# A change to a kernel

A Trainium2 kernel in raw Bass. Each change is traced through the code before it is run; then its result is given, and at the end why.

## The kernel

This version passes the check below. Parts that the changes do not touch are left out, as marked.

~~~python
from contextlib import ExitStack
import concourse.bass as bass
from concourse import mybir
F32 = mybir.dt.float32
BF16 = mybir.dt.bfloat16
F16 = mybir.dt.float16
U32 = mybir.dt.uint32
ALU = mybir.AluOpType
ACT = mybir.ActivationFunctionType
AX = mybir.AxisListType
# ... lines 11 to 16 stand in the diff
    B, T, D = x.shape
    H = w_std.shape[0]
    R = 8
    DH = D // H
    DS = DH - R
    KC = D // P
    E = gate_w.shape[1]
    INTER = w_gate.shape[2]
    I2 = INTER - P
    CAP = 2 * (B * T * 8 // E)
    assert T == P and H == 16 and DH == 32 and KC == 4 and E == 32 and INTER == 192
    nb, ne = NB or B, NE or E
    THRESH = 0.1
    QSCALE = float(DH) ** -0.5
# ... lines 31 to 36 stand in the diff
    slot_d = nc.dram_tensor("slot_scratch", [SLOTS + P, 2], U32, kind="Internal").ap()
    with ExitStack() as whole:
        def sem(name):
            return whole.enter_context(nc.semaphore(name))
        def sbw(name, shape, dt=F32):
            return whole.enter_context(nc.sbuf_tensor(name, shape, dt))
        ps = whole.enter_context(nc.psum_tensor("ps", [P, 8, 512], F32))
        counts = sbw("counts", [P, E], U32)
        with ExitStack() as ctx:
            def sb(name, shape, dt=F32):
                return ctx.enter_context(nc.sbuf_tensor(name, shape, dt))
            ident = sb("ident", [P, P])
# ... lines 49 to 79 left out
            gw = sb("gw", [P, KC, E])
# ... lines 81 to 108 left out
            on = sb("on", [P, D])
# ... lines 110 to 148 left out
            er = sb("er", [P, E])
            top = sb("top", [P, 8])
            er2 = sb("er2", [P, E])
            sel = sb("sel", [P, E])
            selb = sb("selb", [P, E], BF16)
            selacc = sb("selacc", [P, E], BF16)
            s8 = sb("s8", [P, 1])
            r8 = sb("r8", [P, 1])
            wsel = sb("wsel", [P, E])
            slot1 = sb("slot1", [P, E])
            trash = sb("trash", [P, 1])
            tok_f = sb("tok_f", [P, 1])
# ... lines 161 to 166 stand in the diff
            junk = sb("junk", [P, E])
            pair = sb("pair", [P, 8, 2], U32)
            cntf = sb("cntf", [P, E])
            zero = sb("zero", [P, 2 * D])
            wa_loaded = sem("wa_loaded")
# ... lines 172 to 176 left out
            dve_step = sem("dve_step")
            pool_step = sem("pool_step")
# ... lines 179 to 267 left out
            blank = pr[:, :, :, :].rearrange("p a b t -> p (a b t)")[:, 0:2 * SLOTS // P].bitcast(U32)
# ... lines 269 to 271 left out
            def _(sp):
# ... lines 273 to 280 left out
                for k in range(KC):
                    for j, (c0, l0) in enumerate([(0, v_end), (q_end, ql_end)]):
                        sp.dma_start(wqk[:, k, j, :, 0:DS],
                                     wa_v[:, k, c0:c0 + H * DS].rearrange("p (h d) -> p h d", h=H)).then_inc(wa_loaded, 16)
# ... lines 285 to 290 left out
                for t_ in (acc_d, z_d):
                    sp.dma_start(t_[TOK:TOK + GROUP, :].rearrange("(p a) d -> p (a d)", p=P), zero[:, :])\
                      .then_inc(scratch_set, 16)
                sp.dma_start(slot_d[0:SLOTS, :].rearrange("(p s) c -> p (s c)", p=P), blank)\
# ... lines 295 to 297 left out
                for a, (W_, c0) in enumerate([(Wi, 0), (Wf, 32)]):
                    v_ = W_.rearrange("(j k p) n -> p j k n", j=3, p=P)
                    for k in range(KC):
                        sp.dma_start(wg[:, 0, k, c0:c0 + H], v_[:, 0, k, :]).then_inc(wg_loaded, 16)
                        sp.dma_start(wg[:, 1, k, c0:c0 + H], v_[:, 1, k, :]).then_inc(wg_loaded, 16)
# ... lines 303 to 307 left out
                def load(i):
                    sp.wait_ge(x_free, 1)
                    sp.sem_inc(x_free, -1)
                    sp.dma_start(xt[:, :], x[bass.ds(i, 1)].rearrange("a p d -> p (a d)")).then_inc(x_loaded, 16)
                    sp.wait_ge(ct_free, 1)
                    sp.sem_inc(ct_free, -1)
                    sp.dma_start(ct[:, :], ctx_in[bass.ds(i, 1)].rearrange("a p d -> p (a d)")).then_inc(ctx_loaded, 16)
                def store(i):
                    sp.wait_ge(x3_go, 1)
                    sp.sem_inc(x3_go, -1)
                    sp.dma_start(acc_d[bass.ds(i * P, P), :], x3[:, :]).then_inc(x3_stored, 16)
                with sp.Fori(1, nb) as i:
                    load(i)
# ... lines 321 to 327 left out
            def _(pool):
                pool.memset(wg[:, :, :, :], 0.0).then_inc(masks_ready, 1)
                pool.memset(ident[:, :], 0.0)
# ... lines 331 to 339 left out
                pool.memset(bd[:, :, :, :], 0.0).then_inc(pool_step, 1)
                pool.wait_ge(pool_step, 1)
                pool.sem_inc(pool_step, -1)
                pool.memset(ar[0:H, :], 1.0)
                pool.affine_select(out=ident[:, :], in_=ident[:, :], compare_op=ALU.not_equal, fill=1.0, base=0,
                                   pattern=[[-1, P]], channel_multiplier=1)
                pool.affine_select(out=identb[:, :], in_=zerob[:, 0, :], compare_op=ALU.not_equal, fill=1.0, base=0,
                                   pattern=[[-1, P]], channel_multiplier=1)
                pool.affine_select(out=ustrict[:, :], in_=zerob[:, 0, :], compare_op=ALU.is_ge, fill=1.0, base=0,
                                   pattern=[[-1, P]], channel_multiplier=1)
                pool.affine_select(out=mask_ts[:, :, :], in_=zerob[:, :, :], compare_op=ALU.is_ge, fill=NEG, base=0,
                                   pattern=[[0, 4], [-1, P]], channel_multiplier=1)
                pool.affine_select(out=mask_st[:, :, :], in_=zerob[:, :, :], compare_op=ALU.is_ge, fill=NEG, base=0,
                                   pattern=[[0, 4], [1, P]], channel_multiplier=-1)
                pool.affine_select(out=ind[:, :, :], in_=ind[:, :, :], compare_op=ALU.not_equal, fill=1.0, base=0,
                                   pattern=[[-1, 4], [-4, 4]], channel_multiplier=1).then_inc(pool_step, 1)
                pool.wait_ge(pool_step, 1)
                pool.sem_inc(pool_step, -1)
                pool.affine_select(out=bd[32:32 + H, :, :, :], in_=bd[32:32 + H, :, :, :],
                                   compare_op=ALU.not_equal, fill=1.0, base=0,
                                   pattern=[[-1, 4], [-4, 4], [0, T]], channel_multiplier=1).then_inc(pool_step, 1)
                pool.wait_ge(pool_step, 1)
                pool.sem_inc(pool_step, -1)
                pool.iota(steps[:, :], pattern=[[1, T]], base=0, channel_multiplier=0,
                          allow_small_or_imprecise_dtypes=True).then_inc(pool_step, 1)
                pool.wait_ge(pool_step, 1)
                pool.sem_inc(pool_step, -1)
                pool.memset(zero[:, :], 0.0)
# ... lines 368 to 381 stand in the diff
                pool.sem_inc(x3_stored, 16)
                pool.sem_inc(zn_stored, 16)
                pool.sem_inc(pairs_free, 1)
                pool.sem_inc(cd_ctx_free, 1)
                pool.sem_inc(const_ready, 3)
                def a3():
                    pool.wait_ge(e_ready, 1)
                    pool.sem_inc(e_ready, -1)
                    pool.tensor_tensor(gg[:, :, :], gam[:, :, :], ex[:, :, :], ALU.mult).then_inc(g_ready, 1)
                    pool.tensor_tensor(cc[:, :, :], zc[:, :, :], ex[:, :, :], ALU.mult).then_inc(c_ready, 1)
# ... lines 392 to 399 left out
                def c2():
                    pool.wait_ge(m_ready, 1)
                    pool.sem_inc(m_ready, -1)
                    pool.tensor_tensor(bd[0:H, :, :, :].rearrange("h r c t -> h (r c) t"),
                                       ind[:, :, :].rearrange("h r c -> h (r c)").unsqueeze(2).to_broadcast([H, 16, T]),
                                       ncmx[:, :].unsqueeze(1).to_broadcast([H, 16, T]), ALU.mult).then_inc(bd_ready, 1)
                def c5():
                    pool.wait_ge(hn_ready, 1)
                    pool.sem_inc(hn_ready, -1)
                    pool.tensor_tensor(hw[:, :], hn[:, :, :].rearrange("p h d -> p (h d)"), lnsc[:, :], ALU.mult).then_inc(pool_step, 1)
                    pool.wait_ge(pool_step, 1)
                    pool.sem_inc(pool_step, -1)
                    pool.wait_ge(x3_stored, 16)
                    pool.sem_inc(x3_stored, -16)
                    pool.tensor_tensor(x3[:, :], x2[:, :], hw[:, :], ALU.add).then_inc(x3_ready, 1)
                def d1():
                    pool.wait_ge(pairs_ready, 1)
                    pool.sem_inc(pairs_ready, -1)
                    for k in range(8):
                        pool.indirect_dma_start(out=slot_d[:, :], out_offset=bass.IndirectOffsetOnAxis(ap=slots[:, k:k + 1], axis=0),
                                                in_=pair[:, k, :], in_offset=None).then_inc(pairs_stored, 16)
# ... lines 421 to 429 left out
                with pool.Fori(1, nb) as i:
# ... lines 431 to 443 left out
            def _(act):
# ... lines 445 to 450 left out
                for k in range(KC):
                    act.activation(gam[:, k, :], steps[:, :], ACT.Exp, scale=nwpos[:, k:k + 1])
# ... lines 453 to 459 left out
                act.activation(srl[:, 2:4, :], srl[:, 0:2, :], ACT.Exp, scale=0.5).then_inc(srs_ready, 1)
                def rstd_of(n, eps):
# ... lines 462 to 466 left out
                    act.activation(rstd[n][:, :], lnv[n][:, :], ACT.Exp, scale=-0.5).then_inc((rs0, rs1, rs2, rs3)[n], 1)
                def a1():
                    rstd_of(0, eps5)
                def a2():
# ... lines 471 to 476 left out
                    act.activation(vT[:, :, :].rearrange("p k t -> p (k t)"), ps[:, 1, :], ACT.Copy).then_inc(vT_ready, 1)
                def a4():
                    rstd_of(1, eps5)
                def a5():
                    act.wait_ge(xnT_ps, 1)
                    act.sem_inc(xnT_ps, -1)
                    act.activation(xnT[:, :, :].rearrange("p k t -> p (k t)"), ps[:, 3, :], ACT.Copy).then_inc(xnT_ready, 1)
                    act.wait_ge(k_ps, 1)
                    act.sem_inc(k_ps, -1)
                    act.activation(ks[:, :, :].rearrange("p k t -> p (k t)"), ps[:, 1, :], ACT.Copy).then_inc(k_ready, 1)
                    act.wait_ge(v_ps, 1)
                    act.sem_inc(v_ps, -1)
                    act.activation(vs[:, :], ps[:, 2, :], ACT.Copy).then_inc(v_ready, 1)
# ... lines 490 to 497 left out
                def pT_copy(r):
# ... lines 499 to 501 left out
                    act.activation(pT[:, r, :, :].rearrange("p c t -> p (c t)"), ps[:, bank, :], ACT.Copy)\
# ... lines 503 to 510 left out
                def a7():
                    act.wait_ge(oT_ps, 1)
                    act.sem_inc(oT_ps, -1)
                    act.activation(oT[:, :, :].rearrange("p k t -> p (k t)"), ps[:, 0, :], ACT.Copy).then_inc(oT_ready, 1)
                def c1():
# ... lines 516 to 518 left out
                    act.activation(qT[:, :, :].rearrange("p k t -> p (k t)"), ps[:, 4, :], ACT.Copy).then_inc(qT_ready, 1)
                def c2():
# ... lines 521 to 529 left out
                    act.activation(fe[:, :], fa[:, :], ACT.Exp, scale=-1.0).then_inc(act_step, 1)
# ... lines 531 to 535 left out
                    act.activation(efm[:, :], fm[:, :], ACT.Exp, scale=-1.0).then_inc(efm_ready, 1)
# ... lines 537 to 542 left out
                def c5():
# ... lines 544 to 548 left out
                    act.activation(hlv[:, :], hvar[:, :], ACT.Ln, scale=1.0 / DH, bias=eps6[:, :]).then_inc(act_step, 1)
                    act.wait_ge(act_step, 1)
                    act.sem_inc(act_step, -1)
                    act.activation(hrs[:, :], hlv[:, :], ACT.Exp, scale=-0.5).then_inc(hrs_ready, 1)
                def d1(i):
# ... lines 554 to 556 left out
                    act.activation(zT[:, :, :].rearrange("p k t -> p (k t)"), ps[:, 6, :], ACT.Copy).then_inc(zT_ready, 1)
                    act.dma_start(z_d[bass.ds(i * P, P), :], zn[:, :]).then_inc(zn_stored, 16)
                    act.wait_ge(nmx_ready, 1)
                    act.sem_inc(nmx_ready, -1)
                    act.activation(er[:, :], ps[:, 7, 0:E], ACT.Exp, bias=nmx[:, :]).then_inc(er_ready, 1)
# ... lines 562 to 567 left out
                with act.Fori(1, nb) as i:
# ... lines 569 to 585 left out
            def _(pe):
                pe.wait_ge(const_ready, 1)
                pe.sem_inc(const_ready, -1)
                def turn(bank, src, signal):
                    for c in range(4):
                        m = pe.transpose(ps[:, bank, c * P:(c + 1) * P], src(c), ident[:, :])
                    m.then_inc(signal, 1)
# ... lines 593 to 750 left out
            def _(dve):
# ... lines 752 to 809 left out
                for k in range(KC):
# ... lines 811 to 829 left out
                    dve.tensor_scalar(wqk[:, k, 0, :, :], wqk[:, k, 0, :, :], QSCALE, None, ALU.mult).then_inc(dve_step, 1)
# ... lines 831 to 834 left out
                for a, c0 in enumerate((0, 32)):
                    dve.tensor_tensor(wg[:, 1, :, c0:c0 + H], wg[:, 1, :, c0:c0 + H],
                                      cm[:, a, 0, 0:KC * H].rearrange("p (k n) -> p k n", k=KC), ALU.add).then_inc(dve_step, 1)
# ... lines 838 to 840 left out
                def norm(n, src, dst, signal):
# ... lines 842 to 847 left out
                    dve.tensor_scalar(dst, src, mv[n][:, 0:1], rstd[n][:, 0:1], ALU.subtract, ALU.mult).then_inc(signal, 1)
# ... lines 849 to 854 left out
                def a3():
# ... lines 856 to 859 left out
                    dve.tensor_tensor(gv[:, :, :], gg[:, :, :], vT[:, :, :], ALU.mult).then_inc(dve_step, 1)
# ... lines 861 to 864 left out
                    dve.tensor_tensor(cv[:, :, :], cc[:, :, :], vT[:, :, :], ALU.mult).then_inc(ctx_used, 1)
                    dve.tensor_tensor_scan(flat(sq_), flat(dtab), flat(gg), 0.0, ALU.mult, ALU.add)
                    dve.tensor_tensor_scan(flat(sp_), flat(dtab), flat(gv), 0.0, ALU.mult, ALU.add).then_inc(dve_step, 1)
                    dve.wait_ge(dve_step, 1)
                    dve.sem_inc(dve_step, -1)
                    dve.tensor_tensor(cc[:, :, 1:T], cc[:, :, 1:T], sq_[:, :, 0:T - 1], ALU.add)
                    dve.tensor_tensor(cv[:, :, 1:T], cv[:, :, 1:T], sp_[:, :, 0:T - 1], ALU.add).then_inc(dve_step, 1)
# ... lines 872 to 876 left out
                    dve.tensor_tensor(yy[:, :, :], cv[:, :, :], rden[:, :, :], ALU.mult).then_inc(y_ready, 1)
                def a4():
                    dve.wait_ge(yT_ps, 1)
                    dve.sem_inc(yT_ps, -1)
                    dve.tensor_tensor(x1[:, :], xt[:, :], ps[:, 2, :], ALU.add).then_inc(dve_step, 1)
# ... lines 882 to 907 left out
                def a7():
# ... lines 909 to 913 left out
                    dve.tensor_tensor(on[:, :].rearrange("p (c r d) -> p r c d", c=4, r=4),
                                      ps[:, 2, :].rearrange("p (c r d) -> p r c d", c=4, r=4),
                                      rinv[:, :, :].unsqueeze(3).to_broadcast([P, 4, 4, DH]), ALU.mult).then_inc(on_ready, 1)
                    dve.wait_ge(att_ps, 1)
                    dve.sem_inc(att_ps, -1)
                    dve.tensor_tensor(x2[:, :], x1[:, :], ps[:, 1, :], ALU.add).then_inc(dve_step, 1)
# ... lines 920 to 923 left out
                def c2():
                    dve.wait_ge(lf_parts, 1)
                    dve.sem_inc(lf_parts, -1)
                    dve.scalar_tensor_tensor(lf[:, :], fg[:, :], 0.0, fl[:, :], ALU.min, ALU.subtract).then_inc(dve_step, 1)
                    dve.wait_ge(dve_step, 1)
                    dve.sem_inc(dve_step, -1)
                    dve.tensor_tensor_scan(cum[:, :], onesf[0:H, :], lf[:, :], 0.0, ALU.mult, ALU.add).then_inc(dve_step, 1)
                    dve.wait_ge(dve_step, 1)
                    dve.sem_inc(dve_step, -1)
                    dve.tensor_tensor(ar[32:32 + H, :], ig[:, :], cum[:, :], ALU.subtract).then_inc(dve_step, 1)
                    dve.wait_ge(dve_step, 1)
                    dve.sem_inc(dve_step, -1)
                    dve.tensor_tensor_scan(cmx[:, :], onesf[32:32 + H, :], ar[32:32 + H, :], -3.0e38, ALU.mult, ALU.max).then_inc(dve_step, 1)
                    dve.wait_ge(dve_step, 1)
                    dve.sem_inc(dve_step, -1)
                    dve.tensor_scalar(ncmx[:, :], cmx[:, :], -1.0, None, ALU.mult).then_inc(m_ready, 1)
                    dve.tensor_tensor(fm[:, :], cum[:, :], cmx[:, :], ALU.add).then_inc(dve_step, 1)
# ... lines 941 to 943 left out
                def c3():
# ... lines 945 to 947 left out
                    for r in range(4):
# ... lines 949 to 952 left out
                        dve.scalar_tensor_tensor(cm[:, r, :, :].rearrange("p c t -> p (c t)"), ps[:, (5, 7)[r % 2], :], QSCALE,
                                                 dm[:, r, :, :].rearrange("p c t -> p (c t)"), ALU.mult, ALU.mult)\
# ... lines 955 to 957 left out
                def c5():
# ... lines 959 to 963 left out
                    dve.scalar_tensor_tensor(half[0], raw[:, :, :, DH], -1.0, half[2], ALU.mult, ALU.max).then_inc(dve_step, 1)
# ... lines 965 to 969 left out
                    dve.tensor_scalar(nrm[:, :], nrm2[:, :], 1e-6, None, ALU.add).then_inc(dve_step, 1)
# ... lines 971 to 975 left out
                    dve.tensor_tensor(hh[:, :, :].rearrange("p (b h) d -> p b h d", b=2), raw[:, :, :, 0:DH],
                                      rn[:, :].rearrange("p (b h) -> p b h", b=2).unsqueeze(3).to_broadcast([P, 2, 8, DH]),
                                      ALU.mult).then_inc(dve_step, 1)
                    dve.wait_ge(dve_step, 1)
                    dve.sem_inc(dve_step, -1)
                    dve.tensor_reduce(hmu[:, :], hh[:, :, :], AX.X, ALU.add).then_inc(dve_step, 1)
                    dve.wait_ge(dve_step, 1)
                    dve.sem_inc(dve_step, -1)
                    dve.tensor_scalar(hmu2[:, :], hmu[:, :], 1.0 / DH, None, ALU.mult).then_inc(dve_step, 1)
                    dve.wait_ge(dve_step, 1)
                    dve.sem_inc(dve_step, -1)
                    dve.tensor_tensor(hc[:, :, :], hh[:, :, :], wide(hmu2, DH), ALU.subtract).then_inc(hc_ready, 1)
                    dve.wait_ge(hsq_ready, 1)
                    dve.sem_inc(hsq_ready, -1)
                    dve.tensor_reduce(hvar[:, :], hsq[:, :, :], AX.X, ALU.add).then_inc(hvar_ready, 1)
                    dve.wait_ge(hrs_ready, 1)
                    dve.sem_inc(hrs_ready, -1)
                    dve.tensor_tensor(hn[:, :, :], hc[:, :, :], wide(hrs, DH), ALU.mult).then_inc(hn_ready, 1)
                def d1():
# ... lines 995 to 1002 left out
                    dve.tensor_reduce(nmx[:, :], ps[:, 7, 0:E], AX.X, ALU.max, negate=True).then_inc(nmx_ready, 1)
# ... lines 1004 to 1013 left out
                    dve.tensor_reduce(s8[:, :], top[:, :], AX.X, ALU.add).then_inc(dve_step, 1)
# ... lines 1015 to 1017 left out
                    dve.wait_ge(dve_step, 1)
                    dve.sem_inc(dve_step, -1)
                    dve.tensor_scalar(wsel[:, :], er[:, :], r8[:, :], 1.0 / WSC, ALU.mult, ALU.mult).then_inc(dve_step, 1)
                    dve.wait_ge(dve_step, 1)
                    dve.sem_inc(dve_step, -1)
# ... lines 1023 to 1029 stand in the diff
                    dve.wait_ge(dve_step, 1)
                    dve.sem_inc(dve_step, -1)
                    dve.tensor_tensor(selacc[:, :], selacc[:, :], selb[:, :], ALU.add)
                    dve.max(keys[:, :], key2[:, :]).then_inc(dve_step, 1)
                    dve.wait_ge(dve_step, 1)
                    dve.sem_inc(dve_step, -1)
                    dve.tensor_scalar(miss[:, :], keys[:, :], 0.0, trash[:, :], ALU.is_equal, ALU.mult).then_inc(dve_step, 1)
# ... lines 1037 to 1040 left out
                    dve.scalar_tensor_tensor(slots[:, :], miss[:, :], -1.0, keys[:, :], ALU.add, ALU.add)
                    dve.tensor_copy(pair[:, :, 0], tok_f[:, :].to_broadcast([P, 8]))
                    for k in range(8):
                        dve.scalar_tensor_tensor(junk[:, :], key2[:, :], keys[:, k:k + 1], wsel[:, :], ALU.is_equal,
                                                 ALU.mult, accum_out=pair[:, k, 1:2].bitcast(F32)).then_inc(dve_step, 1)
                        dve.wait_ge(dve_step, 1)
                        dve.sem_inc(dve_step, -1)
                    dve.tensor_scalar(tok_f[:, :], tok_f[:, :], float(T), None, ALU.add).then_inc(pairs_ready, 1)
# ... lines 1049 to 1054 left out
                with dve.Fori(1, nb):
# ... lines 1056 to 1065 left out
                    a7()
                c1()
                c2()
                c3()
                c5()
                d1()
# ... lines 1072 to 1078 stand in the diff
                dve.wait_ge(dve_step, 1)
                dve.sem_inc(dve_step, -1)
                dve.wait_ge(zn_stored, 16)
                dve.sem_inc(zn_stored, -16)
                dve.wait_ge(pairs_free, 1)
                dve.sem_inc(pairs_free, -1)
        with ExitStack() as ctx:
            def sb(name, shape, dt=F32):
                return ctx.enter_context(nc.sbuf_tensor(name, shape, dt))
            NGRP = CAP // GROUP
            ident = sb("ident2", [P, P])
            zero_i = sb("zero_i", [P, P])
            wst = sb("wst", [P, KC, 2 * INTER])
            wdst = sb("wdst", [P, 2, D])
            wh = sb("wh", [P, 2, KC, 2 * INTER], F16)
# ... lines 1094 to 1101 stand in the diff
            s1 = sb("s1", [P, GROUP])
            s2 = sb("s2", [I2, GROUP])
            h1 = sb("h1", [P, GROUP])
            h2 = sb("h2", [I2, GROUP])
            hh1 = sb("hh1", [P, GROUP], F16)
            hh2 = sb("hh2", [I2, GROUP], F16)
            hl1 = sb("hl1", [P, GROUP], F16)
            hl2 = sb("hl2", [I2, GROUP], F16)
# ... lines 1110 to 1121 stand in the diff
            rows_free = sem("rows_free")
            rows_ps = sem("rows_ps")
            xh_ready = sem("xh_ready")
            xl_ready = sem("xl_ready")
            gate2_ps = sem("gate2_ps")
# ... lines 1127 to 1157 stand in the diff
                    for src, c1_, c2_ in ((w_gate, 0, 2 * P), (w_up, P, 2 * P + I2)):
                        v_ = src[bass.ds(e, 1)].rearrange("a (k p) n -> p (a k) n", p=P)
                        sp.dma_start(wst[:, :, c1_:c1_ + P], v_[:, :, 0:P]).then_inc(w_loaded, 16)
                        sp.dma_start(wst[:, :, c2_:c2_ + I2], v_[:, :, P:INTER]).then_inc(w_loaded, 16)
# ... lines 1162 to 1184 stand in the diff
                sp.wait_ge(copied, 16)
            @block2.gpsimd
            def _(pool):
                n_added = pool.alloc_register("n_added")
# ... lines 1189 to 1336 stand in the diff
                        a = dve.tensor_tensor(xl[:, :, h * P:(h + 1) * P], ps[:, h, :].rearrange("p (k t) -> p k t", k=KC),
                                              xh[:, :, h * P:(h + 1) * P], ALU.subtract)
                    a.then_inc(xl_ready, 1)
                    dve.wait_ge(s_ready, 1)
# ... lines 1341 to 1354 stand in the diff
def kernel(**inputs):
    import numpy as _np
    import concourse.bacc as _bacc
    from concourse import mybir as _mybir
    from concourse.bass_utils import run_bass_kernel_spmd as _run
# ... lines 1360 to 1369 left out
~~~

## The check

Each version is built for the chip and then run in the instruction-level simulator with its race detector on. The run must end, and the outputs must be finite and agree with the reference within bounds. A version can fail by a data race, a semaphore race, a deadlock, NaN or inf, wrong values, a read of memory that it has not written, or a refusal by the build. The simulator fills memory that was never written with NaN and refuses most reads of bytes that still belong to an earlier tile.

## Change 1, to the kernel above

~~~diff
--- before.py
+++ after.py
@@ -11,6 +11,7 @@
 P = 128
 NEG = -1.0e30
 K_SHIFT = 16.0
+ROUND = 1.5 * 2.0 ** 23
 U_CAP = 70.0
 def build(nc, x, ctx_in, w, u, Wa, Wp, w_std, w_rec, Wi, bi, Wf, bf, ln_scale, gate_w, w_gate, w_up,
           w_down, out, NB=None, NE=None):
@@ -31,6 +32,7 @@
     TOK = B * T
     GROUP = 2 * P
     SLOTS = E * CAP
+    COLS = SLOTS // P
     WSC = 256.0
     acc_d = nc.dram_tensor("acc_scratch", [TOK + GROUP, D], F32, kind="Internal").ap()
     z_d = nc.dram_tensor("z_scratch", [TOK + GROUP, D], F32, kind="Internal").ap()
@@ -161,6 +163,7 @@
             kept = sb("kept", [P, E])
             key = sb("key", [P, E])
             key2 = sb("key2", [P, E])
+            key3 = sb("key3", [P, E])
             keys = sb("keys", [P, 8])
             miss = sb("miss", [P, 8])
             slots = sb("slots", [P, 8], U32)
@@ -368,14 +371,14 @@
                 pool.memset(blank, 0).then_inc(pool_step, 1)
                 pool.wait_ge(pool_step, 1)
                 pool.sem_inc(pool_step, -1)
-                pool.iota(slot1[:, :], pattern=[[CAP, E]], base=1, channel_multiplier=0,
+                pool.iota(slot1[:, :], pattern=[[CAP // P, E]], base=1, channel_multiplier=0,
                           allow_small_or_imprecise_dtypes=True)
                 pool.iota(trash[:, :], pattern=[[1, 1]], base=SLOTS + 1, channel_multiplier=1,
                           allow_small_or_imprecise_dtypes=True)
                 pool.iota(tok_f[:, :], pattern=[[1, 1]], base=0, channel_multiplier=1,
                           allow_small_or_imprecise_dtypes=True)
-                pool.iota(blank.bitcast(mybir.dt.int32).rearrange("p (a s c) -> p a s c", s=GROUP, c=2)[:, :, :, 0],
-                          pattern=[[0, SLOTS // P // GROUP], [1, GROUP]], base=TOK, channel_multiplier=0).then_inc(pool_step, 1)
+                pool.iota(blank.bitcast(mybir.dt.int32).rearrange("p (a s c) -> p a s c", s=2, c=2)[:, :, :, 0],
+                          pattern=[[0, COLS // 2], [P, 2]], base=TOK, channel_multiplier=1).then_inc(pool_step, 1)
                 pool.wait_ge(pool_step, 1)
                 pool.sem_inc(pool_step, -1)
                 pool.sem_inc(zeros_ready, 1)
@@ -1023,7 +1026,17 @@
                     dve.wait_ge(pos_ps, 1)
                     dve.sem_inc(pos_ps, -1)
                     dve.scalar_tensor_tensor(kept[:, :], ps[:, 7, 64:64 + E], float(CAP), sel[:, :], ALU.is_lt, ALU.mult)
-                    dve.tensor_tensor(key[:, :], ps[:, 7, 64:64 + E], slot1[:, :], ALU.add).then_inc(dve_step, 1)
+                    dve.tensor_scalar(key3[:, :], ps[:, 7, 64:64 + E], 0.5 - P / 2, 1.0 / P, ALU.add, ALU.mult).then_inc(dve_step, 1)
+                    dve.wait_ge(dve_step, 1)
+                    dve.sem_inc(dve_step, -1)
+                    dve.scalar_tensor_tensor(key2[:, :], ps[:, 7, 64:64 + E], float(COLS), slot1[:, :], ALU.mult, ALU.add)
+                    dve.tensor_scalar(key3[:, :], key3[:, :], ROUND, None, ALU.add).then_inc(dve_step, 1)
+                    dve.wait_ge(dve_step, 1)
+                    dve.sem_inc(dve_step, -1)
+                    dve.tensor_scalar(key3[:, :], key3[:, :], ROUND, 1.0 - P * COLS, ALU.subtract, ALU.mult).then_inc(dve_step, 1)
+                    dve.wait_ge(dve_step, 1)
+                    dve.sem_inc(dve_step, -1)
+                    dve.tensor_tensor(key[:, :], key2[:, :], key3[:, :], ALU.add).then_inc(dve_step, 1)
                     dve.wait_ge(dve_step, 1)
                     dve.sem_inc(dve_step, -1)
                     dve.tensor_tensor(key2[:, :], key[:, :], kept[:, :], ALU.mult).then_inc(dve_step, 1)
@@ -1072,7 +1085,7 @@
                 dve.sem_inc(sel_ready, 1)
                 dve.wait_ge(cnt_ps, 1)
                 dve.sem_inc(cnt_ps, -1)
-                dve.tensor_scalar(cntf[:, :], ps[:, 7, 0:E], float(CAP), None, ALU.min).then_inc(dve_step, 1)
+                dve.tensor_scalar(cntf[:, :], ps[:, 7, 0:E], float(CAP), 1.0, ALU.min, ALU.max).then_inc(dve_step, 1)
                 dve.wait_ge(dve_step, 1)
                 dve.sem_inc(dve_step, -1)
                 dve.tensor_copy(counts[:, :], cntf[:, :]).then_inc(dve_step, 1)
@@ -1094,8 +1107,11 @@
             wl = sb("wl", [P, 2, KC, 2 * INTER], F16)
             dh = sb("dh", [P, 2, 2, D], F16)
             dl = sb("dl", [P, 2, 2, D], F16)
-            meta = sb("meta", [P, 2, 2], U32)
-            meta_y = sb("meta_y", [P, 2, 2], U32)
+            slot_t = sb("slot_t", [P, COLS, 2], U32)
+            m_in = sb("m_in", [P, 2, 2], U32)
+            m_a = sb("m_a", [P, 2, 2], U32)
+            m_b = sb("m_b", [P, 2, 2], U32)
+            m_add = sb("m_add", [P, 2, 2], U32)
             xg = sb("xg", [P, 2, D])
             xh = sb("xh", [P, KC, GROUP], F16)
             xl = sb("xl", [P, KC, GROUP], F16)
@@ -1110,12 +1126,12 @@
             y = sb("y", [P, 2, D])
             w_loaded = sem("w_loaded")
             w_staged = sem("w_staged")
+            hi_ready = sem("hi_ready")
+            slots_loaded = sem("slots_loaded")
             wh_ready0 = sem("wh_ready0")
             wh_ready1 = sem("wh_ready1")
             w_free0 = sem("w_free0")
             w_free1 = sem("w_free1")
-            meta_loaded = sem("meta_loaded")
-            meta_free = sem("meta_free")
             meta_ready = sem("meta_ready")
             rows_landed = sem("rows_landed")
             rows_ready = sem("rows_ready")
@@ -1127,31 +1143,32 @@
             gate_ps = sem("gate_ps")
             up_ps = sem("up_ps")
             s_ready = sem("s_ready")
-            h32_ready = sem("h32_ready")
             hh_ready = sem("hh_ready")
-            h_ready = sem("h_ready")
+            hl_ready = sem("hl_ready")
             y_ps = sem("y_ps")
             wy_ready = sem("wy_ready")
             added = sem("added")
             copied = sem("copied")
+            m_free = sem("m_free")
             set_step = sem("set_step")
             moe_step = sem("moe_step")
             id_ready = sem("id_ready")
             all_added = sem("all_added")
+            v_step = sem("v_step")
             wh_ready = (wh_ready0, wh_ready1)
             w_free = (w_free0, w_free1)
             block2 = ctx.enter_context(nc.Block())
-            def pairs_of_experts(eng, expert, first=None):
+            def pairs_of_experts(eng, expert):
                 with eng.Fori(0, ne // 2 - 1) as i:
                     for j in range(2):
                         expert(2 * i + j, j, True)
                 for j in range(2):
                     expert(ne - 2 + j, j, j == 0)
-            def groups(eng, e, group):
-                n = eng.value_load(counts[0:1, bass.ds(e, 1)], min_val=0, max_val=CAP)
-                with eng.Fori(0, NGRP) as g:
+            def other_groups(eng, e, group):
+                n = eng.value_load(counts[0:1, bass.ds(e, 1)], min_val=1, max_val=CAP)
+                with eng.Fori(1, NGRP) as g:
                     with eng.If(n > g * GROUP):
-                        group(e, g)
+                        group(g)
             @block2.sync
             def _(sp):
                 def load(e):
@@ -1162,23 +1179,14 @@
                     v_ = w_down[bass.ds(e, 1)].rearrange("a i d -> (a i) d")
                     sp.dma_start(wdst[:, 0, :], v_[0:P, :]).then_inc(w_loaded, 16)
                     sp.dma_start(wdst[0:I2, 1, :], v_[P:INTER, :]).then_inc(w_loaded, 16)
-                def group(e, g):
-                    sp.wait_ge(meta_free, 1)
-                    sp.sem_inc(meta_free, -1)
-                    sp.dma_start(meta[:, :, :], slot_d[bass.ds(e * CAP + g * GROUP, GROUP), :].rearrange("(h p) c -> p h c", p=P))\
-                      .then_inc(meta_loaded, 16)
-                def expert(e, j, more):
-                    if more:
-                        sp.wait_ge(w_staged, 1)
-                        sp.sem_inc(w_staged, -1)
-                        load(e + 1)
-                    groups(sp, e, group)
+                sp.dma_start(slot_t[:, :, :], slot_d[0:SLOTS, :].rearrange("(p s) c -> p s c", p=P)).then_inc(slots_loaded, 16)
                 load(0)
-                pairs_of_experts(sp, expert)
+                with sp.Fori(1, ne) as e:
+                    sp.wait_ge(w_staged, 1)
+                    sp.sem_inc(w_staged, -1)
+                    load(e)
                 sp.wait_ge(w_staged, 1)
                 sp.sem_inc(w_staged, -1)
-                sp.wait_ge(meta_free, 1)
-                sp.sem_inc(meta_free, -1)
                 sp.wait_ge(all_added, 1)
                 sp.sem_inc(all_added, -1)
                 sp.dma_start(out.rearrange("b t d -> (b t) d"), acc_d[0:TOK, :]).then_inc(copied, 16)
@@ -1189,148 +1197,191 @@
                 n_rows = pool.alloc_register("n_rows")
                 pool.reg_mov(n_added, 0)
                 pool.reg_mov(n_rows, 0)
-                def split(j):
-                    pool.wait_ge(w_loaded, 96)
-                    pool.sem_inc(w_loaded, -96)
-                    pool.tensor_scalar(wst[:, :, :], wst[:, :, :], WSC, None, ALU.mult).then_inc(pool_step, 1)
+                def shift():
+                    pool.tensor_copy(m_add[:, :, :], m_b[:, :, :]).then_inc(pool_step, 1)
                     pool.wait_ge(pool_step, 1)
                     pool.sem_inc(pool_step, -1)
-                    pool.tensor_scalar(wdst[:, 0, :], wdst[:, 0, :], WSC, None, ALU.mult).then_inc(pool_step, 1)
+                    pool.sem_inc(meta_ready, 1)
+                    pool.tensor_copy(m_b[:, :, :], m_a[:, :, :]).then_inc(pool_step, 1)
                     pool.wait_ge(pool_step, 1)
                     pool.sem_inc(pool_step, -1)
-                    pool.tensor_scalar(wdst[0:I2, 1, :], wdst[0:I2, 1, :], WSC, None, ALU.mult).then_inc(pool_step, 1)
-                    pool.wait_ge(pool_step, 1)
-                    pool.sem_inc(pool_step, -1)
-                    pool.tensor_copy(wh[:, j, :, :], wst[:, :, :])
-                    pool.tensor_copy(dh[:, j, 0, :], wdst[:, 0, :])
-                    pool.tensor_copy(dh[0:I2, j, 1, :], wdst[0:I2, 1, :]).then_inc(pool_step, 1)
-                    pool.wait_ge(pool_step, 1)
-                    pool.sem_inc(pool_step, -1)
-                    pool.tensor_tensor(wl[:, j, :, :], wst[:, :, :], wh[:, j, :, :], ALU.subtract)
-                    pool.tensor_tensor(dl[:, j, 0, :], wdst[:, 0, :], dh[:, j, 0, :], ALU.subtract)
-                    pool.tensor_tensor(dl[0:I2, j, 1, :], wdst[0:I2, 1, :], dh[0:I2, j, 1, :], ALU.subtract).then_inc(pool_step, 1)
-                    pool.wait_ge(pool_step, 1)
-                    pool.sem_inc(pool_step, -1)
-                    pool.sem_inc(wh_ready[j], 1)
-                    pool.sem_inc(w_staged, 1)
                 def add_rows():
                     pool.wait_ge(wy_ready, 1)
                     pool.sem_inc(wy_ready, -1)
                     pool.reg_add(n_added, n_added, 32)
-                    added_ = pool.snap(n_added, min_val=32, max_val=32 * (E * NGRP + 1))
                     for h in range(2):
-                        pool.indirect_dma_start(out=acc_d[:, :], out_offset=bass.IndirectOffsetOnAxis(ap=meta_y[:, h, 0:1], axis=0),
+                        pool.indirect_dma_start(out=acc_d[:, :], out_offset=bass.IndirectOffsetOnAxis(ap=m_add[:, h, 0:1], axis=0),
                                                 in_=y[:, h, :], in_offset=None, compute_op=ALU.add).then_inc(added, 16)
-                    pool.wait_ge(added, added_)
-                def group(e, g):
-                    pool.wait_ge(meta_loaded, 16)
-                    pool.sem_inc(meta_loaded, -16)
+                def group(col):
                     pool.wait_ge(rows_free, 1)
                     pool.sem_inc(rows_free, -1)
+                    pool.tensor_copy(m_in[:, :, :], slot_t[:, bass.ds(col, 2), :]).then_inc(pool_step, 1)
+                    pool.wait_ge(pool_step, 1)
+                    pool.sem_inc(pool_step, -1)
+                    added_ = pool.snap(n_added, min_val=32, max_val=32 * (E * NGRP + 3))
                     pool.reg_add(n_rows, n_rows, 32)
+                    landed = pool.snap(n_rows, min_val=32, max_val=32 * E * NGRP)
                     for h in range(2):
                         pool.indirect_dma_start(out=xg[:, h, :], out_offset=None, in_=z_d[:, :],
-                                                in_offset=bass.IndirectOffsetOnAxis(ap=meta[:, h, 0:1], axis=0)).then_inc(rows_landed, 16)
-                    landed = pool.snap(n_rows, min_val=32, max_val=32 * E * NGRP)
-                    add_rows()
+                                                in_offset=bass.IndirectOffsetOnAxis(ap=m_in[:, h, 0:1], axis=0)).then_inc(rows_landed, 16)
+                    pool.wait_ge(added, added_)
+                    pool.sem_inc(m_free, 1)
+                    pool.wait_ge(m_free, 1)
+                    pool.sem_inc(m_free, -1)
+                    shift()
+                    pool.tensor_copy(m_a[:, :, :], m_in[:, :, :]).then_inc(pool_step, 1)
+                    pool.wait_ge(pool_step, 1)
+                    pool.sem_inc(pool_step, -1)
                     pool.wait_ge(rows_landed, landed)
                     pool.sem_inc(rows_ready, 1)
-                    pool.tensor_copy(meta_y[:, :, :], meta[:, :, :]).then_inc(set_step, 1)
-                    pool.wait_ge(set_step, 1)
-                    pool.sem_inc(set_step, -1)
-                    pool.sem_inc(meta_ready, 1)
-                    pool.sem_inc(meta_free, 1)
+                    add_rows()
                 def expert(e, j, more):
-                    if more:
-                        pool.wait_ge(w_free[1 - j], 1)
-                        pool.sem_inc(w_free[1 - j], -1)
-                        split(1 - j)
-                    groups(pool, e, group)
+                    group(e * (CAP // P))
+                    other_groups(pool, e, lambda g: group(e * (CAP // P) + g * 2))
                 pool.memset(zero_i[:, :], 0.0)
+                for t_ in (hh1, hh2, hl1, hl2):
+                    pool.memset(t_[:, :], 0.0)
+                pool.memset(dh[:, 1, :, :], 0.0)
+                pool.memset(dl[:, 1, :, :], 0.0)
                 pool.memset(y[:, :, :], 0.0)
-                pool.iota(meta_y[:, :, :].bitcast(mybir.dt.int32), pattern=[[P, 2], [0, 2]], base=TOK, channel_multiplier=1).then_inc(set_step, 1)
-                pool.wait_ge(set_step, 1)
-                pool.sem_inc(set_step, -1)
+                for t_ in (m_a, m_b, m_add):
+                    pool.memset(t_[:, :, :], 0).then_inc(pool_step, 1)
+                    pool.wait_ge(pool_step, 1)
+                    pool.sem_inc(pool_step, -1)
+                    pool.iota(t_[:, :, 0].bitcast(mybir.dt.int32), pattern=[[P, 2]], base=TOK, channel_multiplier=1).then_inc(pool_step, 1)
+                    pool.wait_ge(pool_step, 1)
+                    pool.sem_inc(pool_step, -1)
                 pool.affine_select(out=ident[:, :], in_=zero_i[:, :], compare_op=ALU.not_equal, fill=1.0, base=0,
-                                   pattern=[[-1, P]], channel_multiplier=1).then_inc(id_ready, 1)
+                                   pattern=[[-1, P]], channel_multiplier=1).then_inc(pool_step, 1)
+                pool.wait_ge(pool_step, 1)
+                pool.sem_inc(pool_step, -1)
+                pool.sem_inc(id_ready, 1)
+                pool.sem_inc(rows_free, 1)
                 pool.sem_inc(wy_ready, 1)
-                pool.sem_inc(rows_free, 1)
-                pool.sem_inc(meta_free, 1)
-                pool.sem_inc(w_free[1], 1)
-                split(0)
+                pool.wait_ge(slots_loaded, 16)
+                pool.sem_inc(slots_loaded, -16)
+                add_rows()
+                pool.sem_inc(wy_ready, 1)
                 pairs_of_experts(pool, expert)
-                add_rows()
+                for last in range(2):
+                    added_ = pool.snap(n_added, min_val=32, max_val=32 * (E * NGRP + 3))
+                    pool.wait_ge(added, added_)
+                    pool.sem_inc(m_free, 1)
+                    pool.wait_ge(m_free, 1)
+                    pool.sem_inc(m_free, -1)
+                    shift()
+                    add_rows()
+                added_ = pool.snap(n_added, min_val=32, max_val=32 * (E * NGRP + 3))
+                pool.wait_ge(added, added_)
                 pool.sem_inc(all_added, 1)
             @block2.tensor
             def _(pe):
-                def group_of(j):
-                    def group(e, g):
-                        pe.wait_ge(rows_ready, 1)
-                        pe.sem_inc(rows_ready, -1)
-                        for h in range(2):
-                            for k in range(KC):
-                                m = pe.transpose(ps[:, h, k * P:(k + 1) * P], xg[:, h, k * P:(k + 1) * P], ident[:, :])
-                        m.then_inc(rows_ps, 1)
-                        pe.wait_ge(xl_ready, 1)
-                        pe.sem_inc(xl_ready, -1)
-                        for n, (dst, signal) in enumerate(((ps[:, 3, 0:GROUP], gate2_ps), (ps[:, 2, 0:GROUP], gate_ps),
-                                                           (ps[:, 4, 0:GROUP], up_ps))):
-                            c0 = (2 * P, 0, P)[n]
-                            for k in range(KC):
-                                w_hi, w_lo = wh[:, j, k, c0:c0 + P], wl[:, j, k, c0:c0 + P]
-                                pe.matmul(dst, w_hi, xh[:, k, :], start=(k == 0), stop=False)
-                                pe.matmul(dst, w_hi, xl[:, k, :], start=False, stop=False)
-                                m = pe.matmul(dst, w_lo, xh[:, k, :], start=False, stop=(k == KC - 1))
-                            m.then_inc(signal, 1)
-                        pe.wait_ge(h_ready, 1)
-                        pe.sem_inc(h_ready, -1)
-                        for h in range(2):
-                            o, t = ps[:, 5 + h, :], slice(h * P, h * P + P)
-                            pe.matmul(o, hh1[:, t], dh[:, j, 0, :], start=True, stop=False)
-                            pe.matmul(o, hh1[:, t], dl[:, j, 0, :], start=False, stop=False)
-                            pe.matmul(o, hl1[:, t], dh[:, j, 0, :], start=False, stop=False)
-                            pe.matmul(o, hh2[:, t], dh[0:I2, j, 1, :], start=False, stop=False)
-                            pe.matmul(o, hh2[:, t], dl[0:I2, j, 1, :], start=False, stop=False)
-                            pe.matmul(o, hl2[:, t], dh[0:I2, j, 1, :], start=False, stop=True).then_inc(y_ps, 1)
-                    return group
+                def turn():
+                    pe.wait_ge(rows_ready, 1)
+                    pe.sem_inc(rows_ready, -1)
+                    for h in range(2):
+                        for k in range(KC):
+                            m = pe.transpose(ps[:, h, k * P:(k + 1) * P], xg[:, h, k * P:(k + 1) * P], ident[:, :])
+                    m.then_inc(rows_ps, 1)
+                def down(j):
+                    pe.wait_ge(hh_ready, 1)
+                    pe.sem_inc(hh_ready, -1)
+                    for h in range(2):
+                        o, t = ps[:, 5 + h, :], slice(h * P, h * P + P)
+                        pe.matmul(o, hh1[:, t], dh[:, j, 0, :], start=True, stop=False)
+                        pe.matmul(o, hh1[:, t], dl[:, j, 0, :], start=False, stop=False)
+                        pe.matmul(o, hh2[:, t], dh[0:I2, j, 1, :], start=False, stop=False)
+                        pe.matmul(o, hh2[:, t], dl[0:I2, j, 1, :], start=False, stop=False)
+                    pe.wait_ge(hl_ready, 1)
+                    pe.sem_inc(hl_ready, -1)
+                    for h in range(2):
+                        o, t = ps[:, 5 + h, :], slice(h * P, h * P + P)
+                        pe.matmul(o, hl1[:, t], dh[:, j, 0, :], start=False, stop=False)
+                        pe.matmul(o, hl2[:, t], dh[0:I2, j, 1, :], start=False, stop=True).then_inc(y_ps, 1)
+                def gate_up(j):
+                    pe.wait_ge(xl_ready, 1)
+                    pe.sem_inc(xl_ready, -1)
+                    for c0, dst, signal in ((2 * P, 3, gate2_ps), (0, 2, gate_ps), (P, 4, up_ps)):
+                        for k in range(KC):
+                            w_hi, w_lo = wh[:, j, k, c0:c0 + P], wl[:, j, k, c0:c0 + P]
+                            pe.matmul(ps[:, dst, 0:GROUP], w_hi, xh[:, k, :], start=(k == 0), stop=False)
+                            pe.matmul(ps[:, dst, 0:GROUP], w_hi, xl[:, k, :], start=False, stop=False)
+                            m = pe.matmul(ps[:, dst, 0:GROUP], w_lo, xh[:, k, :], start=False, stop=(k == KC - 1))
+                        m.then_inc(signal, 1)
                 def expert(e, j, more):
+                    turn()
+                    down(1 - j)
+                    pe.drain().then_inc(w_free[1 - j], 1)
                     pe.wait_ge(wh_ready[j], 1)
                     pe.sem_inc(wh_ready[j], -1)
-                    groups(pe, e, group_of(j))
-                    pe.drain().then_inc(w_free[j], 1)
+                    gate_up(j)
+                    def group(g):
+                        turn()
+                        down(j)
+                        gate_up(j)
+                    other_groups(pe, e, group)
                 pe.wait_ge(id_ready, 1)
                 pe.sem_inc(id_ready, -1)
+                pe.sem_inc(hh_ready, 1)
+                pe.sem_inc(hl_ready, 1)
                 pairs_of_experts(pe, expert)
+                down(1)
             @block2.scalar
             def _(act):
-                def group(e, g):
+                def split_high(j):
+                    act.wait_ge(w_loaded, 96)
+                    act.sem_inc(w_loaded, -96)
+                    act.activation(wh[:, j, :, :], wst[:, :, :], ACT.Copy, scale=WSC)
+                    act.activation(dh[:, j, 0, :], wdst[:, 0, :], ACT.Copy, scale=WSC)
+                    act.activation(dh[0:I2, j, 1, :], wdst[0:I2, 1, :], ACT.Copy, scale=WSC).then_inc(hi_ready, 1)
+                def weigh():
+                    act.wait_ge(meta_ready, 1)
+                    act.sem_inc(meta_ready, -1)
+                    for h in range(2):
+                        act.wait_ge(y_ps, 1)
+                        act.sem_inc(y_ps, -1)
+                        a = act.activation(y[:, h, :], ps[:, 5 + h, :], ACT.Copy, scale=m_add[:, h, 1:2].bitcast(F32))
+                    a.then_inc(wy_ready, 1)
+                def group(g=0):
                     act.wait_ge(rows_ps, 1)
                     act.sem_inc(rows_ps, -1)
                     act.sem_inc(rows_free, 1)
                     for h in range(2):
                         a = act.activation(xh[:, :, h * P:(h + 1) * P], ps[:, h, :].rearrange("p (k t) -> p k t", k=KC), ACT.Copy)
                     a.then_inc(xh_ready, 1)
+                    weigh()
                     act.wait_ge(gate2_ps, 1)
                     act.sem_inc(gate2_ps, -1)
                     act.activation(s2[:, :], ps[0:I2, 3, 0:GROUP], ACT.Silu, scale=1.0 / WSC)
                     act.wait_ge(gate_ps, 1)
                     act.sem_inc(gate_ps, -1)
                     act.activation(s1[:, :], ps[:, 2, 0:GROUP], ACT.Silu, scale=1.0 / WSC).then_inc(s_ready, 1)
-                    act.wait_ge(h32_ready, 1)
-                    act.sem_inc(h32_ready, -1)
-                    act.activation(hh1[:, :], h1[:, :], ACT.Copy)
-                    act.activation(hh2[:, :], h2[:, :], ACT.Copy).then_inc(hh_ready, 1)
-                    act.wait_ge(meta_ready, 1)
-                    act.sem_inc(meta_ready, -1)
-                    for h in range(2):
-                        act.wait_ge(y_ps, 1)
-                        act.sem_inc(y_ps, -1)
-                        a = act.activation(y[:, h, :], ps[:, 5 + h, :], ACT.Copy, scale=meta_y[:, h, 1:2].bitcast(F32))
-                    a.then_inc(wy_ready, 1)
-                pairs_of_experts(act, lambda e, j, more: groups(act, e, group))
+                def expert(e, j, more):
+                    group()
+                    act.wait_ge(w_free[1 - j], 1)
+                    act.sem_inc(w_free[1 - j], -1)
+                    if more:
+                        split_high(1 - j)
+                    other_groups(act, e, group)
+                split_high(0)
+                act.wait_ge(meta_ready, 1)
+                act.sem_inc(meta_ready, -1)
+                pairs_of_experts(act, expert)
+                weigh()
             @block2.vector
             def _(dve):
-                def group(e, g):
+                def split_low(j):
+                    dve.wait_ge(hi_ready, 1)
+                    dve.sem_inc(hi_ready, -1)
+                    dve.scalar_tensor_tensor(wl[:, j, :, :], wst[:, :, :], WSC, wh[:, j, :, :], ALU.mult, ALU.subtract)
+                    dve.scalar_tensor_tensor(dl[:, j, 0, :], wdst[:, 0, :], WSC, dh[:, j, 0, :], ALU.mult, ALU.subtract)
+                    dve.scalar_tensor_tensor(dl[0:I2, j, 1, :], wdst[0:I2, 1, :], WSC, dh[0:I2, j, 1, :],
+                                             ALU.mult, ALU.subtract).then_inc(dve_step, 1)
+                    dve.wait_ge(dve_step, 1)
+                    dve.sem_inc(dve_step, -1)
+                    dve.sem_inc(wh_ready[j], 1)
+                    dve.sem_inc(w_staged, 1)
+                def group(g=0):
                     dve.wait_ge(xh_ready, 1)
                     dve.sem_inc(xh_ready, -1)
                     for h in range(2):
@@ -1341,14 +1392,22 @@
                     dve.sem_inc(s_ready, -1)
                     dve.wait_ge(up_ps, 1)
                     dve.sem_inc(up_ps, -1)
-                    dve.scalar_tensor_tensor(h1[:, :], ps[:, 4, 0:GROUP], 1.0 / WSC, s1[:, :], ALU.mult, ALU.mult)
-                    dve.scalar_tensor_tensor(h2[:, :], ps[I2:2 * I2, 3, 0:GROUP], 1.0 / WSC, s2[:, :], ALU.mult, ALU.mult)\
-                       .then_inc(h32_ready, 1)
-                    dve.wait_ge(hh_ready, 1)
-                    dve.sem_inc(hh_ready, -1)
+                    up1, up2 = ps[:, 4, 0:GROUP], ps[I2:2 * I2, 3, 0:GROUP]
+                    dve.scalar_tensor_tensor(hh1[:, :], up1, 1.0 / WSC, s1[:, :], ALU.mult, ALU.mult)
+                    dve.scalar_tensor_tensor(hh2[:, :], up2, 1.0 / WSC, s2[:, :], ALU.mult, ALU.mult).then_inc(hh_ready, 1)
+                    dve.scalar_tensor_tensor(h1[:, :], up1, 1.0 / WSC, s1[:, :], ALU.mult, ALU.mult)
+                    dve.scalar_tensor_tensor(h2[:, :], up2, 1.0 / WSC, s2[:, :], ALU.mult, ALU.mult).then_inc(dve_step, 1)
+                    dve.wait_ge(dve_step, 1)
+                    dve.sem_inc(dve_step, -1)
                     dve.tensor_tensor(hl1[:, :], h1[:, :], hh1[:, :], ALU.subtract)
-                    dve.tensor_tensor(hl2[:, :], h2[:, :], hh2[:, :], ALU.subtract).then_inc(h_ready, 1)
-                pairs_of_experts(dve, lambda e, j, more: groups(dve, e, group))
+                    dve.tensor_tensor(hl2[:, :], h2[:, :], hh2[:, :], ALU.subtract).then_inc(hl_ready, 1)
+                def expert(e, j, more):
+                    group()
+                    if more:
+                        split_low(1 - j)
+                    other_groups(dve, e, group)
+                split_low(0)
+                pairs_of_experts(dve, expert)
 _INS = ['x', 'ctx_2048', 'L0_xattn_w', 'L0_xattn_u', 'L0_ffn_Wa', 'L0_ffn_Wp', 'L0_ffn_w_std', 'L0_ffn_w_rec',
         'L1_xattn_Wi', 'L1_xattn_bi', 'L1_xattn_Wf', 'L1_xattn_bf', 'L1_xattn_ln_scale', 'L1_ffn_gate_w',
         'L1_ffn_w_gate', 'L1_ffn_w_up', 'L1_ffn_w_down']
~~~

### Trace

1. The hunks, in order.
- Adds `ROUND`, `COLS = SLOTS // P` and SBUF `key3`.
- Pool setup: `slot1` steps `CAP // P` per expert; the `blank` iota becomes `TOK + p + 128*s`.
- DVE `d1`: `key` is built from bank 7 through `key3`, `key2`, `slot1`.
- `cntf` is clamped to at least 1.
- Block 2: `meta`, `meta_y` give way to `slot_t`, `m_in`, `m_a`, `m_b`, `m_add`. New semaphores: `hi_ready`, `slots_loaded`, `hl_ready`, `m_free`, `v_step` (unused).
- `groups` becomes `other_groups`; group 0 always runs.
- SP loads `slot_t` once and loops weight loads on `w_staged`.
- Pool loses `split`, gains `shift`, memsets and a prologue `add_rows`.
- PE is split into `turn`, `down`, `gate_up` (banks 0-1, 5-6, 2-4), with `down` one group late.
- ACT gains `split_high` and `weigh`; DVE gains `split_low` and writes `hh1`, `hh2` directly.

2. Slot arithmetic. B is not printed; `CAP = 64*B`, `COLS = CAP/4`. For pos = 128q + r, `(pos - 63.5)/128 = q + (r - 63.5)/128`, whose fraction stays within ±0.497, so adding `ROUND` and subtracting it yields q. Then key = pos·COLS + 1 + e·CAP/128 + q(1 − 128·COLS) = r·COLS + e·CAP/128 + q + 1. Row key−1 of `slot_d` is partition r, column e·CAP/128 + q of `"(p s) c -> p s c"`. Group g reads columns `e*(CAP//P) + g*2` and the next one, which is q = 2g, 2g+1. The blank entries are TOK + p + 128h, unique within one scatter and below `TOK + GROUP`. The mapping holds.

3. DVE ordering in `d1`. Every `key3` rewrite is followed by a `dve_step` wait. `key2` and `kept` are written before a waited instruction and read after it. No open read-after-write remains.

4. Pool sequence of signals. Before any group: `rows_free` +1, `wy_ready` +1, `add_rows()` (takes it, n_added = 32, scatters zero `y` to the trash rows of `m_add`), then `pool.sem_inc(wy_ready, 1)`. Group 0 waits `added >= 32`, runs `shift()` (`meta_ready` #1), waits `rows_landed`, raises `rows_ready`, and its `add_rows` takes the second preset. Group k waits `added >= 32(k+1)` before `shift` rewrites `m_add`, so the earlier scatter's offsets are finished with.

5. Metadata alignment. After group k: `m_a` = in_k, `m_b` = in_(k−1), `m_add` = in_(k−2). ACT drops `meta_ready` #1 in its prologue, so `weigh` in ACT group k takes #(k+2), from Pool group k+1, where `m_add` = in_(k−1). PE's `down` in group k computes group k−1. The scale matches, and Pool group k+1's `add_rows` uses the same `m_add`. With N groups Pool raises N+2 and ACT takes 1+N+1. For `wy_ready`, 2+N+1 raised equals 1+N+2 taken.

6. Can `meta_ready` #1 and #2 be confused? ACT's prologue wait follows `split_high(0)`, which needs six weight DMAs. Raise #2 comes in Pool group 1, which waits `rows_free`. ACT raises that in its group 0, after the prologue wait and decrement. So #2 cannot precede the first wait. Later raises follow `added`, which follows `wy_ready`, which follows the `weigh` that took the previous one.

7. Does `y` get overwritten under a scatter? `weigh` in ACT group k waits on the `meta_ready` raised after `pool.wait_ge(added, added_)` in Pool group k+1. That covers group k's scatter. `xg` is regathered only after `rows_free`, which follows `rows_ps`. `m_in` is rewritten after the previous group's `rows_landed` wait.

8. `wy_ready` presets. Both are raised and taken on Pool in program order. ACT's first raise needs `meta_ready` #2, issued after Pool has taken both presets. Each wait has one possible source.

9. `hh_ready`, `hl_ready`. PE raises each once and takes them in expert 0's `down(1)`, which reads `hh1..hl2`, `dh[:, 1]`, `dl[:, 1]`. Pool memsets those before the waited `affine_select` and `id_ready`. DVE's first raise follows `up_ps`, after that `down`. DVE's writes of `hh*` in group k follow `up_ps` of `gate_up` k. The Trainium skill, "TensorE: Matmul & The Clock Gate", states that matmuls start and end in program order, so `down` in group k has finished reading.

10. PSUM in `down`. h = 0 uses bank 5 and h = 1 uses bank 6, each with one `start=True`; the interleaved groups share no bank. `y_ps` rises once after each bank's last matmul, and `weigh` reads bank 5 while PE writes only bank 6. Is bank 5 rewritten before ACT has read it? `down` k+1 waits `hh_ready`, which follows `s_ready`, raised by ACT's Silu after `weigh` k in ACT's FIFO queue. Two raises of `y_ps` come from one engine, and the first wait needs only the first.

11. Banks 0-4. `turn` k+1 comes after `gate_up` k, which waited `xl_ready`; DVE and ACT have then read banks 0-1. `gate_up` k+1 comes after `down`'s `hl_ready` wait, so the reads of banks 2, 3, 4 are done. ACT's bank 3 read is partitions 0-63 and precedes `s_ready`. ACT's write of `xh` in k+1 follows `rows_ps`, after `gate_up` k in PE order.

12. Weights. Expert e's first `down(1 - j)` finishes expert e−1's last group, then `pe.drain().then_inc(w_free[1 - j], 1)`. ACT takes it before `split_high(1 - j)`: 32 raises, 32 waits. `w_staged` has 32 raises against 31 + 1 waits. `hi_ready`, `wh_ready` and `w_loaded` have 32 rounds each. `load(e)` waits `w_staged`, which follows DVE's read of `wst`, which follows `hi_ready`. The final `down(1)` matches expert 31, j = 1. `split_high(0)` and the Pool memsets touch different halves of `dh`.

13. Deadlock. Trip 0: Pool g0 → PE `turn` → ACT `rows_free` → Pool g1 `shift` → `weigh` (`y_ps` from the zero `down`) → `wy_ready` → Pool g1 `add_rows`. `gate_up` needs `xl_ready` and `wh_ready[0]` from `split_low(0)`, which is independent. At an expert boundary `split_high` needs `load(e+1)`, which was released by the earlier `split_low`. At the end, the first tail `shift` stands in for group N and the second serves the last `weigh()`. No cycle appears.

14. First reads and legality. `slot_t` is read after `slots_loaded`. `m_a`, `m_b`, `m_add` are memset and given an iota with waits. Each new DVE op takes one PSUM input; `split_low`'s SBUF inputs all start at partition 0. The Trainium skill does not say whether GpSimd accepts the register-held column in `slot_t[:, bass.ds(col, 2), :]`. The prologue scatter reads `y` and `m_add` after waited `pool_step` rounds that follow their writes. `hh*` written as F16 and `hl = h − hh` keep the split exact.

15. Weighing. No certain fault was found. The riskiest new access is `shift` rewriting `m_add` while a scatter or `weigh` may still use it; `pool.wait_ge(added, added_)` closes it. Residual risk lies in the dynamic Pool slice at build time and in the self-raised presets. The forecast is a pass.

Verdict before the run: it passes the check (chance of passing: 66 in 100).

### Result

The version passed the check.

## Why change 1 passed

A near version failed with a data race:

~~~text
RaceCondition: Single-core race (core 0)
WRITE(y) without proper synchronization with prior op READ(y) that updates added to 48, but this WRITE only waited on added >= 32. The prior op is SDMA packets on SWDGE queue 0 (qPoolDynamic) engines 0,1,2,3,4,5,6,7,8,9,10,11,12,13,14,15 (#260 on engine 0).
Prior Instruction I-1941 :  PL DMACopy out=[dt.float32@acc_scratch_set:[[512, 4352], [1, 512]]] in=[dt.float32@y_set:[[1024, 128], [1, 512]], dt.uint32@m_add_set:[[4, 128], [1, 1]], R[Pool_last_index_1939]] queue=qPoolDynamic mode=Copy oob_is_err=True cce_op=AluOpType.add single_packet=False ant_dge_precooked=False  update:S[added]+=16
[cut]
~~~

From that version to this one:

~~~diff
--- before.py
+++ after.py
@@ -15,5 +15,5 @@
 U_CAP = 70.0
 def build(nc, x, ctx_in, w, u, Wa, Wp, w_std, w_rec, Wi, bi, Wf, bf, ln_scale, gate_w, w_gate, w_up,
-          w_down, out, NB=32, NE=4):
+          w_down, out, NB=None, NE=None):
     B, T, D = x.shape
     H = w_std.shape[0]
@@ -1365,4 +1365,6 @@
                     other_groups(act, e, group)
                 split_high(0)
+                act.wait_ge(meta_ready, 1)
+                act.sem_inc(meta_ready, -1)
                 pairs_of_experts(act, expert)
                 weigh()
~~~

The riskiest place is the write of `y` in ACT's `weigh` against Pool's scatter in `add_rows`, which reads `y` and `m_add` and is not awaited where it is issued. The rule comes from the code: `weigh` in ACT group k can be ordered behind Pool group k's scatter only through `meta_ready`, raised in `shift()` after `pool.wait_ge(added, added_)`. Pool group k raises it behind `added >= 32(k+1)`, and then issues two more scatter DMAs, taking `added` to 32(k+2).

In the near version ACT lacked the prologue pair `act.wait_ge(meta_ready, 1)` / `act.sem_inc(meta_ready, -1)` after `split_high(0)`. Its first `weigh` took the raise of Pool group 0, which stands behind `added >= 32` only, while that group's own scatter could still read `y`. The message matches: the write of `y` waited on `added >= 32`, and the prior read I-1941 on the Pool queue takes `added` to 48, the first of group 0's two DMAs (32 + 16). The printed part of the message does not name the writer; in the code the activation in `weigh` is the only write of `y` after the prologue memset. The other differing line, the defaults `NB=32, NE=4`, sets only loop counts and does not touch group 0.

With the pair, the first raise is dropped, and `weigh` in ACT group k takes the raise of Pool group k+1, behind `added >= 32(k+2)`: 64 for k = 0, covering both DMAs. The Trainium skill, "DMA: Bandwidth & Descriptors", states that only the full completion count shows a DMA finished. The simulator pass settles nothing about the chip.

The trace in hindsight. Steps 5 and 7 decided it: the prologue drops the first `meta_ready`, so `weigh` k stands behind `added >= 32(k+2)`, which covers group k's scatter. Step 12's count for `w_free` holds: 32 raises and 32 waits, of which 31 precede a `split_high(1 - j)`, since expert 31 has `more` false. Step 14 overstates two points: several new DVE ops take no PSUM input, so the claim holds as at most one, and the split is not exact, since `hl1` and `hl2` are themselves rounded to F16. Step 15 named the rewrite of `m_add` as riskiest, while the near version broke on `y`, the access of step 7. The doubt of step 14 is settled for the build and the simulator: `slot_t[:, bass.ds(col, 2), :]` was accepted. Step 2 left B symbolic; the 4352 rows of `acc_scratch` in the message (`TOK + GROUP`) give B = 32.

To carry over. When a change delays a pipeline stage by one group and leaves a DMA unawaited at issue, number each raise of the hand-off semaphore and work out which DMA completion count the first consumer wait stands behind. Check that this count covers the last DMA that reads the buffer about to be rewritten.
